# A change to a kernel

A Trainium2 kernel in raw Bass. Each change is traced through the code before it is run; then its result is given, and at the end why.

## The inputs

From the reference program:

~~~python
kernel_name = 'mk_adaln_d2_jaxref_r8_e0b873'
~~~

The reference program's inputs, by name, type and shape:

~~~text
L0_attn_x: float32 [2, 1024, 512]
L0_attn_wq_a: float32 [128, 512]
L0_attn_q_a_ln_w: float32 [128]
L0_attn_wq_b: float32 [4096, 128]
L0_attn_wkv_a: float32 [96, 512]
L0_attn_kv_a_ln_w: float32 [32]
L0_attn_wkv_b: float32 [6144, 32]
L0_attn_wo: float32 [512, 4096]
L0_ffn_W_base: float32 [512, 512]
L0_ffn_b_base: float32 [512]
L0_ffn_W_router: float32 [8, 512]
L0_ffn_b_router: float32 [8]
L0_ffn_lora_A: float32 [8, 512, 16]
L0_ffn_lora_B: float32 [8, 16, 512]
L0_c: float32 [2, 512]
L0_wmod: float32 [512, 3072]
L1_attn_wq: float32 [512, 512]
L1_attn_wk: float32 [512, 16]
L1_attn_wv: float32 [512, 16]
L1_attn_wo: float32 [512, 512]
L1_ffn_W_base: float32 [512, 512]
L1_ffn_b_base: float32 [512]
L1_ffn_enc0: float32 [32, 512]
L1_ffn_enc1: float32 [8, 512]
L1_ffn_coefs0: float32 [3, 512, 32]
L1_ffn_coefs1: float32 [3, 512, 8]
L1_ffn_mask0: bool [3, 512, 32]
L1_ffn_mask1: bool [3, 512, 8]
L1_c: float32 [2, 512]
L1_wmod: float32 [512, 3072]
~~~

## The kernel

This version passes the check below. Parts that the changes do not touch are left out, as marked.

~~~python
import math
from contextlib import ExitStack
import numpy as np
import concourse.bass as bass
from concourse import mybir
F32 = mybir.dt.float32
F32R = mybir.dt.float32r
U8 = mybir.dt.uint8
I32 = mybir.dt.int32
ALU = mybir.AluOpType
ACT = mybir.ActivationFunctionType
AX_X = mybir.AxisListType.X
P = 128
B, S, D = 2, 1024, 512
C = D // P
H = 32
NOPE, ROPE, VD, LAT = 64, 64, 128, 32
RH = ROPE // 2
QA = 128
HD = 16
G = 4
NG = H // G
TILES = S // P
HALF = 512
E, R = 8, 16
# ... lines 26 to 32 left out
LOWEST = -3.0e38
BELOW = -1.0e38
KR = LAT + ROPE
MR = KR
CREDIT = 64
def at(n):
    return n + CREDIT
def semaphores(ctx, nc, prefix, names):
    return {name: ctx.enter_context(nc.semaphore(prefix + name)) for name in names.split()}
def words(ap):
    return ap.bitcast(F32)
def apart(eng, passed):
    eng.sem_inc(passed)
def in_pairs(eng, first, last, body):
    if last - first >= 4:
        with eng.Fori(0, (last - first) // 2) as i:
            for slot in (0, 1):
                body(i * 2 + (first + slot), slot, i + first // 2)
    else:
        for k in range(first, last):
            body(k, k % 2, k // 2)
def modulation(nc, name, c_t, wmod, mod_t, gates):
    with ExitStack() as ctx:
        sb = lambda n, s, d=F32: ctx.enter_context(nc.sbuf_tensor(name + n, s, d))
# ... lines 57 to 63 left out
        gps = ctx.enter_context(nc.psum_tensor(name + "gps", [P, 4, D], F32))
        cps = ctx.enter_context(nc.psum_tensor(name + "cps", [P, D], F32))
        KIND = (0, 1, 3, 4)
        GATE = (2, 5)
        with nc.Block() as block:
            @block.sync
            def _(sp):
                sp.dma_start(cin[:], c_t).then_inc(s["c_in"], 16)
                for part, arrived in ((GATE[0], "gate_a_in"), (GATE[1], "gate_b_in"), *((part, "cols_in") for part in KIND)):
                    sp.dma_start(w[:, :, part * D:(part + 1) * D],
                                 wmod[:, part * D:(part + 1) * D].rearrange("(k p) n -> p k n", p=P)).then_inc(s[arrived], 16)
            @block.scalar
            def _(act):
                act.wait_ge(s["c_in"], 16)
                nc.scalar.activation(ex[:], cin[:], ACT.Exp, scale=-1.0).then_inc(s["exp_done"], 1)
# ... lines 79 to 89 left out
                        nc.vector.tensor_copy(rep[:, b, k, :], silu[:, k, b:b + 1].to_broadcast([P, P])).then_inc(s["spread"], 1)
# ... lines 91 to 129 left out
        sb = lambda n, s, d=F32: ctx.enter_context(nc.sbuf_tensor("jw_" + n, s, d))
# ... lines 131 to 137 left out
        wo = sb("wo", [VD, 2, G, D])
# ... lines 139 to 141 left out
        vps = ctx.enter_context(nc.psum_tensor("jw_vps", [P, 2, 512], F32))
# ... lines 143 to 180 left out
            def _(dve):
                dve.wait_ge(s["small_in"], 80)
                nc.vector.tensor_scalar(wq[:, :, 1:3, :], rope[:], lnw[:, 0:1], SCALE0, ALU.mult, ALU.mult).then_inc(s["rope_done"], 1)
                dve.wait_ge(s["lat_psum"], 1)
                for c in range(2):
                    nc.vector.tensor_scalar(wq[:, 4 * c:4 * c + 4, 0, :], lps[:, c, :].rearrange("p (g n) -> p g n", n=P),
                                            lnw[:, 0:1], SCALE0, ALU.mult, ALU.mult).then_inc(s["lat_done"], 1)
            @block.scalar
            def _(act):
                for g in range(NG):
                    act.wait_ge(s["vo_psum"], g + 1)
                    if g >= 2:
                        act.wait_ge(vo_out[g % 2], 16 * (g // 2))
                    nc.scalar.activation(vo[:, g % 2, :], vps[:, g % 2, :], ACT.Copy).then_inc(s["vo_done"], 1)
        clear(nc, s)
NORM_SEMS = "stats_done meanvar_done std_done rstd_done xn_done h_psum h_done"
HALVES = 2
TH = TILES // HALVES
def tiles(h):
    return range(TH * h, TH * (h + 1))
def norm_tensors(sb, ps, banks):
    return (sb("st", [P, TILES, 6]), sb("mv", [P, TILES, 2]), sb("sd", [P, 2, TILES, 1]), sb("xn", [P, TILES, D]),
            sb("h_t", [P, TILES, C, P]), ps("hps", [P, banks, C, P]))
def half_stats(nc, dve, s, b, h, st, mv):
    dve.wait_ge(s["stats_done"], at(b * TILES + TH * (h + 1)))
    for n0 in tiles(h):
        nc.vector.bn_aggr(mv[:, n0, :], st[:, n0, :]).then_inc(s["meanvar_done"], 1)
def half_deviation(nc, act, s, b, h, mv, sd, eps):
    act.wait_ge(s["meanvar_done"], at(b * TILES + TH * (h + 1)))
    ts = slice(TH * h, TH * (h + 1))
    nc.scalar.activation(sd[:, 0, ts, :], mv[:, ts, 1:2], ACT.Sqrt, bias=eps[:, 0:1]).then_inc(s["std_done"], 1)
def half_norm(nc, dve, s, b, h, x, mv, sd, xn):
    ts = slice(TH * h, TH * (h + 1))
# ... lines 214 to 216 left out
    for n0 in tiles(h):
# ... lines 218 to 223 left out
        tr = nc.tensor.transpose(hps[:, n0 % banks, c, :], xn[:, n0, c * P:(c + 1) * P], ident[:])
    tr.then_inc(s["h_psum"], 1)
def modulate(nc, act, s, b, n0, hps, banks, h_t, mod_t, kind):
    act.wait_ge(s["h_psum"], at(n0 + b * TILES + 1))
    for c in range(C):
        nc.scalar.activation(h_t[:, n0, c, :], hps[:, n0 % banks, c, :], ACT.Identity, bias=mod_t[:, kind, c, b:b + 1],
                             scale=mod_t[:, kind + 1, c, b:b + 1]).then_inc(s["h_done"], 1)
def clear(nc, *groups):
    with nc.Block() as block:
        @block.sync
        def _(sp):
            for sems in groups:
                for sem in sems.values():
                    sp.sem_clear(sem)
# ... lines 238 to 240 left out
        def _(sp):
            for name, sem in sems.items():
                if "_in" not in name:
                    sp.sem_inc(sem, CREDIT)
# ... lines 245 to 248 left out
        nm = f"la{b}_"
        sb = lambda n, sh, d=F32: ctx.enter_context(nc.sbuf_tensor(nm + n, sh, d))
        ps = lambda n, sh: ctx.enter_context(nc.psum_tensor(nm + n, sh, F32))
        own = semaphores(ctx, nc, nm, "w_in x_in0 x_in1")
# ... lines 253 to 256 left out
        st, mv, sd, xn, h_t, hps = norm_tensors(sb, ps, 2)
# ... lines 258 to 263 left out
        aps = ps("aps", [P, TH, 512])
# ... lines 265 to 268 left out
            def _(sp):
                for h in range(HALVES):
                    sp.dma_start(xt[:, TH * h:TH * (h + 1), :], x_in[b * S + HALF * h:b * S + HALF * (h + 1), :].rearrange("(n p) d -> p n d", p=P)).then_inc(x_in_sem[h], 16)
                    if h == 0:
                        sp.dma_start(w[:], t["w_a"].rearrange("(k p) n -> p k n", p=P)).then_inc(w_in, 16)
# ... lines 274 to 372 left out
UNITS = G * (4 + 8)
QUADS = UNITS // G
RING = 12
BANKS0, BANKS1 = 2, 3
MBANKS = 3
QK = [(qc, kt) for qc in range(2) for kt in range(4 * qc + 4)]
# ... lines 379 to 385 left out
def steps(eng, step):
    step(-2, 0, -1, False, False, True)
    step(-1, 1, -1, False, True, True)
    in_pairs(eng, 0, NG - 2, lambda t, slot, turn: step(t, slot, turn, True, True, True))
    step(NG - 2, 0, NG // 2 - 1, True, True, False)
    step(NG - 1, 1, NG // 2 - 1, True, False, False)
# ... lines 392 to 408 left out
        nm = f"at{b}_"
        sb = lambda n, sh, d=F32: ctx.enter_context(nc.sbuf_tensor(nm + n, sh, d))
        ps = lambda n, sh: ctx.enter_context(nc.psum_tensor(nm + n, sh, F32))
# ... lines 412 to 416 left out
        prob = sb("prob", [P, RING, HALF])
        junk = sb("junk", [P, 2, HALF])
        mxd, mxf = sb("mxd", [P, G, TILES]), sb("mxf", [P, G, TILES // 2])
        mrow = sb("mrow", [G * TILES, P], F32R)
        o_sb, d_sb = sb("o_sb", [P, HALF]), sb("d_sb", [P, HALF])
        scp = [ps(f"scp{i}", [P, HALF]) for i in range(BANKS0)]
        mxp = [ps(f"mxp{i}", [P, HALF]) for i in range(MBANKS)]
        op, dp, pj = ps("op", [P, HALF]), ps("dp", [P, HALF]), ps("pj", [P, HALF])
        q_in, lo_in, m_in, wq_in = (s["q_in0"], s["q_in1"]), (s["lo_in0"], s["lo_in1"]), (s["m_in0"], s["m_in1"]), (s["wq_in0"], s["wq_in1"])
        g0 = b * NG
        MOVES = 16 * 3 * G
# ... lines 428 to 468 left out
                def step(t, slot, turn, scores, maxima, project):
                    t = t + g0
                    for n in range(QUADS):
                        for u in P_AT.get(n, ()) if project else ():
                            if u % 3 == 2:
                                rotate(t + 2, u // 3, slot, turn, maxima)
# ... lines 475 to 477 left out
                def copy_out(t, hf):
                    act.wait_ge(s["pv_done"], at(t * QUADS + (12 if hf else 4)))
                    act.wait_ge(s["out_done"], at(2 * t + hf))
                    nc.scalar.activation(d_sb[:], dp[:], ACT.Copy).then_inc(s["d_copied"], 1)
                    nc.scalar.activation(o_sb[:], op[:], ACT.Copy).then_inc(s["o_copied"], 1)
# ... lines 483 to 561 left out
                            nc.vector.tensor_tensor(mxd[:, :, TILES // 2:TILES], mxd[:, :, TILES // 2:TILES], mxf[:], ALU.max).then_inc(s["mx_joined"], 1)
# ... lines 563 to 582 left out
                    nc.tensor.matmul(out, k.klo[0:KR, ks], qhi[slot][0:KR, j, cols], start=False, stop=True).then_inc(s["sc_ready"], 1)
                def maximum(t, slot, u, j, qt, part):
                    k0 = HALF if qt >= 4 and part == 1 else 0
                    w = HALF if qt >= 4 and part == 0 else max((qt % 4 + 1) * P, 2 * P)
                    pe.wait_ge(s["mx_done"], at(t * UNITS + u + 1 - MBANKS))
                    nc.tensor.matmul(mxp[u % MBANKS][:, 0:w], qhi[slot][0:KR, j, qt * P:(qt + 1) * P], k.khi[0:KR, k0:k0 + w],
                                     start=True, stop=True).then_inc(s["mx_ready"], 1)
# ... lines 590 to 617 left out
                            nc.tensor.transpose(pj[0:G * TILES, 0:P], mxd[:].rearrange("p j q -> p (j q)"), k.ident[:]).then_inc(s["mt_ready"], 1)
# ... lines 619 to 635 left out
OUT_SEMS = " y_psum gated x1_done f_psum biased gated2 x2_done"
# ... lines 637 to 660 left out
    for n0 in range(TILES):
# ... lines 662 to 667 left out
        nm = f"ff{b}_"
        sb = lambda n, sh, d=F32: ctx.enter_context(nc.sbuf_tensor(nm + n, sh, d))
        ps = lambda n, sh: ctx.enter_context(nc.psum_tensor(nm + n, sh, F32))
        own = semaphores(ctx, nc, nm, "wo_in w_in x_in0 x_in1 x_out")
        wo_in, w_in, x_in_sem, x_out_sem = own["wo_in"], own["w_in"], (own["x_in0"], own["x_in1"]), own["x_out"]
        wo = sb("wo", [P, NG, D])
# ... lines 674 to 676 left out
        st, mv, sd, xn, h_t, hps = norm_tensors(sb, ps, 1)
# ... lines 678 to 680 left out
        yps, fps = ps("yps", [P, 2, D]), ps("fps", [P, 2, D])
# ... lines 682 to 778 left out
                    nc.vector.tensor_tensor(sel, eq, cum, ALU.mult).then_inc(s["sel_done"], 1)
# ... lines 780 to 813 left out
def join_feed1(nc, t, w_dram):
    with ExitStack() as ctx:
        sb = lambda n, sh, d=F32: ctx.enter_context(nc.sbuf_tensor("jf_" + n, sh, d))
# ... lines 817 to 820 left out
        gps = ctx.enter_context(nc.psum_tensor("jf_gps", [LOW, D], F32))
# ... lines 822 to 858 left out
def queries1(nc, s, x_in, b, t, k, q_dram):
    with ExitStack() as ctx:
        nm = f"qk{b}_"
        sb = lambda n, sh, d=F32: ctx.enter_context(nc.sbuf_tensor(nm + n, sh, d))
        ps = lambda n, sh: ctx.enter_context(nc.psum_tensor(nm + n, sh, F32))
        own = semaphores(ctx, nc, nm, "w_in keys_in q_out x_in0 x_in1")
        q_out = own["q_out"]
        w_in, keys_in, x_in_sem = own["w_in"], own["keys_in"], (own["x_in0"], own["x_in1"])
        wq, wkv = sb("wq", [P, C, D]), sb("wkv", [P, C, 2 * HD])
        xt = sb("xt", [P, TILES, D])
        st, mv, sd, xn, h_t, hps = norm_tensors(sb, ps, 2)
        kv = sb("kv", [P, TILES, HD])
        k_hi, k_lo = sb("k_hi", [HD, S], F32R), sb("k_lo", [HD, S], F32R)
        qps, vps, tps = ps("qps", [P, 4, HALF]), ps("vps", [P, TILES, 64]), ps("tps", [P, HALF])
        with nc.Block() as block:
            @block.sync
            def _(sp):
                for h in range(HALVES):
                    sp.dma_start(xt[:, TH * h:TH * (h + 1), :], x_in[b * S + HALF * h:b * S + HALF * (h + 1), :].rearrange("(n p) d -> p n d", p=P)).then_inc(x_in_sem[h], 16)
# ... lines 878 to 880 left out
                for h in range(HALVES):
                    for m in range(C):
                        sp.wait_ge(s["qlo_done"], at(C * (h + b * HALVES) + m + 1))
# ... lines 884 to 892 stand in the diff
                def half(h):
                    g = h + b * HALVES
                    for n0 in tiles(h):
                        turn_normed(nc, pe, s, b, n0, xn, k.ident, hps, 2)
                    pe.wait_ge(s["kv_done"], at(g))
                    pe.wait_ge(s["v_done"], at(g))
                    for n0 in tiles(h):
                        pe.wait_ge(s["h_done"], at(C * (n0 + b * TILES + 1)))
                        for c in range(C):
                            mm = nc.tensor.matmul(vps[:, n0, 0:2 * HD], h_t[:, n0, c, :], wkv[:, c, :], start=(c == 0), stop=(c == C - 1))
                    mm.then_inc(s["v_psum"], 1)
                    for m in range(C):
                        pe.wait_ge(s["qlo_done"], at(C * (g - 1) + m + 1))
                        for c in range(C):
                            mm = nc.tensor.matmul(qps[:, m, :], wq[:, c, m * P:(m + 1) * P], h_t[:, TH * h:TH * (h + 1), c, :], start=(c == 0), stop=(c == C - 1))
# ... lines 908 to 910 left out
                    for n0 in tiles(h):
                        tr = nc.tensor.transpose(tps[0:HD, (n0 - TH * h) * P:(n0 - TH * h + 1) * P], kv[:, n0, :], k.ident[:])
# ... lines 913 to 917 left out
            def _(act):
                for h in range(HALVES):
                    half_deviation(nc, act, s, b, h, mv, sd, k.ln_eps)
                for h in range(HALVES):
# ... lines 922 to 924 left out
                    for m in range(C):
                        act.wait_ge(s["q_psum"], at(C * g + m + 1))
                        nc.scalar.activation(k.qp_hi[:, m, HALF * h:HALF * (h + 1)], qps[:, m, :], ACT.Copy, scale=SCALE1).then_inc(s["qhi_done"], 1)
            @block.vector
            def _(dve):
                for h in range(HALVES):
                    dve.wait_ge(x_in_sem[h], 16)
                    for n0 in tiles(h):
                        nc.vector.bn_stats(st[:, n0, :], xt[:, n0, :]).then_inc(s["stats_done"], 1)
                    half_stats(nc, dve, s, b, h, st, mv)
                    half_norm(nc, dve, s, b, h, xt, mv, sd, xn)
                for h in range(HALVES):
# ... lines 937 to 943 stand in the diff
                                                       op0=ALU.mult, op1=ALU.subtract).then_inc(s["qlo_done"], 1)
                    dve.wait_ge(s["k_t_psum"], at(g + 1))
                    nc.vector.tensor_copy(k_hi[:, cols], tps[0:HD, :]).then_inc(s["khi_done"], 1)
# ... lines 947 to 1122 stand in the diff
        sb = lambda n, sh, d=F32: ctx.enter_context(nc.sbuf_tensor(nm + n, sh, d))
        ps = lambda n, sh: ctx.enter_context(nc.psum_tensor(nm + n, sh, F32))
# ... lines 1125 to 1134 stand in the diff
                sp.dma_start(wo[:], t["wo1"].rearrange("(k p) n -> p k n", p=P)).then_inc(wo_in, 16)
                load_x(sp, b, xt, x_in, x_in_sem)
                sp.dma_start(wf[:], w_dram.rearrange("(k p) n -> p k n", p=P)).then_inc(w_in, 16)
                sp.dma_start(bias[:], t["b_base1"]).then_inc(w_in, 16)
# ... lines 1139 to 1158 stand in the diff
                        n = n0 + b * TILES
                        pe.wait_ge(s["h_done"], at(C * n + C))
                        pe.wait_ge(s["biased"], at(n - 1))
                        for c in range(C):
                            mm = nc.tensor.matmul(fps[:, n0 % 2, :], h_t[:, n0, c, :], wf[:, c, :], start=(c == 0), stop=(c == C - 1))
                        mm.then_inc(s["f_psum"], 1)
# ... lines 1165 to 1171 stand in the diff
                normed(0)
                for n0 in range(TH + 2, TILES):
                    project(n0)
                pe.wait_ge(w_in, 32)
                feed(0)
                normed(1)
# ... lines 1178 to 1198 stand in the diff
                    first_residual(nc, dve, s, b, n0, x_in_sem, yps, xt, x1, st, k.gates)
                for n0 in tiles(0):
                    first(n0)
                half_stats(nc, dve, s, b, 0, st, mv)
                half_norm(nc, dve, s, b, 0, x1, mv, sd, xn)
                for n0 in tiles(1):
# ... lines 1205 to 1216 left out
        after = ctx.enter_context(nc.sbuf_tensor("co_after", [P, 3 * P], F32))
        with nc.Block() as block:
            @block.vector
            def _(dve):
                dve.wait_ge(s["ident_done"], 1)
                nc.vector.tensor_copy(k.ident_r[:], k.ident[:]).then_inc(s["rounded"], 1)
                dve.wait_ge(s["after_done"], 1)
                nc.vector.tensor_copy(k.after_r[:], after[:]).then_inc(s["rounded"], 1)
# ... lines 1225 to 1242 left out
def layer0(nc, k, t, x_in, x_mid, scratch):
    with ExitStack() as ctx:
        sb = lambda n, sh, d=F32: ctx.enter_context(nc.sbuf_tensor("l0_" + n, sh, d))
        k.mod_t, k.gates = sb("mod", [P, 4, C, B]), sb("gates", [P, 2, B, D])
        modulation(nc, "m0_", t["c0"], t["wmod0"], k.mod_t, k.gates)
        join_weights(nc, t, scratch["wq0"], scratch["wout0"])
        sa = semaphores(ctx, nc, "a0_", IN0)
        sc = semaphores(ctx, nc, "c0_", FF0)
        st = semaphores(ctx, nc, "t0_", ATT0)
# ... lines 1252 to 1254 left out
        for b in range(B):
            with ExitStack() as inner:
# ... lines 1257 to 1261 left out
                with ExitStack() as first:
# ... lines 1263 to 1266 left out
                    with nc.Block() as block:
                        @block.sync
                        def _(sp):
                            for dst, name in ((k.cos_t, "cos_t"), (k.sin_t, "sin_t"), (k.cos_n, "cos_n"), (k.sin_n, "sin_n"), (k.kv_ln, "kv_ln")):
                                sp.dma_start(dst[:], t[name]).then_inc(sems["table_in"], 16)
                            sp.wait_ge(sems["table_in"], 80)
                        @block.vector
                        def _(dve):
                            nc.vector.memset(k.khi[MR:MR + 1, :].bitcast(F32), 1.0).then_inc(sems["one_row"], 1)
                    clear(nc, sems)
                    latents(nc, sa, x_in, b, t, k)
                attention0(nc, st, k, b, scratch["wq0"])
            feed0(nc, sc, k, b, x_in, scratch["wout0"], t, x_mid)
        clear(nc, sa, sc, st)
# ... lines 1281 to 1311 stand in the diff
    with ExitStack() as ctx:
        sb = lambda n, sh, d=F32: ctx.enter_context(nc.sbuf_tensor(n, sh, d))
        k = Kept()
        k.ident, k.causal, k.ones = sb("ident", [P, P]), sb("causal", [P, HALF]), sb("ones", [P, LAT])
        k.ident_r, k.after_r = sb("ident_r", [P, P], F32R), sb("after_r", [P, 3 * P], F32R)
        k.zeros, k.count, k.ln_eps = sb("zeros", [P, E]), sb("count", [P, E]), sb("ln_eps", [P, 1])
# ... lines 1318 to 1321 left out
def rope_tables():
    base, factor, orig = 10000.0, 128.0, 1024
# ... lines 1324 to 1338 left out
def lay_out(i):
    a = {n: np.asarray(v) for n, v in i.items()}
    col = lambda c: np.ascontiguousarray(c.T.reshape(C, P, B).transpose(1, 0, 2))
    rows = lambda v: np.broadcast_to(v.reshape(1, -1), (P, v.size))
# ... lines 1343 to 1370 left out
SCRATCH = {"wq0": (NG, QA, 3 * P), "wout0": (NG, P, D), "x_mid": (B * S, D), "w_feed1": (D, D), "queries1": (2, C, P, S)}
# ... lines 1372 to 1377 left out
    scratch = {n: nc.dram_tensor(f"scratch_{n}", shape, F32, kind="Internal").ap() for n, shape in SCRATCH.items()}
# ... lines 1379 to 1382 left out
~~~

## The check

Each version is built for the chip and then run in the instruction-level simulator with its race detector on. The run must end, and the outputs must be finite and agree with the reference within bounds. A version can fail by a data race, a semaphore race, a deadlock, NaN or inf, wrong values, a read of memory that it has not written, or a refusal by the build. The simulator fills memory that was never written with NaN and refuses most reads of bytes that still belong to an earlier tile. The race detector takes semaphore waits and drains, with what follows from them, as order. Queue order serves between TensorE's matmuls and transposes, except in the row-tile case below; on another engine it does not order a compute instruction's write after an earlier compute instruction's read, whatever the distance. It also counts as data races, when nothing orders them, two engines on one PSUM bank and 32-partition quadrant, reads included; two matmuls from different row tiles of one tiling mode into one bank and quadrant; and two Pool instructions in which different Q7 cores both read or both write the same 16 partitions, the cores being counted from each operand's start partition. A wait on an engine's compute instruction covers its earlier compute instructions. Most reads of SBUF or PSUM bytes last written under another tensor's name are refused, padding included.

## Change 1, to the kernel above

~~~diff
--- before.py
+++ after.py
@@ -884,9 +884,10 @@
                         for part, src in enumerate((k.qp_hi, k.qp_lo)):
                             sp.dma_start(q_dram[part, m, :, HALF * h:HALF * (h + 1)], words(src[:, m, HALF * h:HALF * (h + 1)])).then_inc(q_out, 16)
                 sp.wait_ge(s["klo_done"], at((b + 1) * HALVES))
-                for blk in range(4):
-                    sp.dma_start(words(k.keys[HD * blk:HD * (blk + 1), :]), words((k_hi, k_lo)[blk % 2][:])).then_inc(keys_in, 16)
-                sp.wait_ge(keys_in, 64)
+                for base in (0, RG):
+                    for blk, src in enumerate((k_hi, k_lo, k_hi)):
+                        sp.dma_start(words(k.keys[base + HD * blk:base + HD * (blk + 1), b, :]), words(src[:])).then_inc(keys_in, 16)
+                sp.wait_ge(keys_in, 16 * 6)
                 sp.wait_ge(q_out, 16 * 2 * HALVES * C)
             @block.tensor
             def _(pe):
@@ -937,7 +938,7 @@
                     g, ts, cols = h + b * HALVES, slice(TH * h, TH * (h + 1)), slice(HALF * h, HALF * (h + 1))
                     dve.wait_ge(s["v_psum"], at(g + 1))
                     nc.vector.tensor_copy(kv[:, ts, :], vps[:, ts, 0:HD]).then_inc(s["kv_done"], 1)
-                    nc.vector.tensor_copy(k.vn[:, ts, 0:HD], vps[:, ts, HD:2 * HD]).then_inc(s["v_done"], 1)
+                    nc.vector.tensor_copy(k.vn[:, b, ts, 0:HD], vps[:, ts, HD:2 * HD]).then_inc(s["v_done"], 1)
                     for m in range(C):
                         dve.wait_ge(s["qhi_done"], at(C * g + m + 1))
                         nc.vector.scalar_tensor_tensor(out=k.qp_lo[:, m, cols], in0=qps[:, m, :], scalar=SCALE1, in1=k.qp_hi[:, m, cols].bitcast(F32),
@@ -947,176 +948,259 @@
                     dve.wait_ge(s["khi_done"], at(g + 1))
                     nc.vector.tensor_tensor(k_lo[:, cols], tps[0:HD, :], k_hi[:, cols].bitcast(F32), ALU.subtract).then_inc(s["klo_done"], 1)
         clear(nc, own)
-M_AT1 = {1: 3, 2: 5, 3: 5, 4: 5, 5: 5, 6: 5, 7: 5, 8: 5, 9: 5, 10: 5}
-ATT1 = ("q_in0 q_in1 m_in0 m_in1 "
-        "passed sc_ready exp_done pv_done u_copied u_turned rd_done out_done mx_ready mx_done mx_joined mt_ready mrow_done")
-def attention1(nc, s, k, b, q_dram):
+RG = 64
+MAXROW = 3 * HD
+STEPS1 = B * NG
+PAIRS = G // 2
+SLOTS1 = 4
+QRING = 6
+QSETS = QUADS * STEPS1
+MX1 = [(j, qt, part) for qt in range(TILES) for part in range(1 + qt // 4) for j in range(G)]
+LEAD = UNITS + 16
+TURN_AT = 9
+DIAGONAL = [n for n, (qc, kt) in enumerate(QK) if kt >= 4 * qc]
+ATT1 = ("q_in0 q_in1 q_in2 q_in3 m_in0 m_in1 m_in2 m_in3 passed sc_ready exp_done sel_done pv_done u_copied mx_ready mx_done mx_joined "
+        "mt_ready mrow_done u_moved sum_out sum_in recip_done recip_out recip_in att_done")
+def max_banks():
+    order = [("max", u) for u in range(LEAD)] + [("turn", 0)]
+    for q in range(QSETS):
+        if q % QUADS == TURN_AT and q // QUADS + 1 < STEPS1:
+            order.append(("turn", q // QUADS + 1))
+        order += [("max", u) for u in range(LEAD + G * q, min(LEAD + G * q + G, UNITS * STEPS1))]
+    return {what: (i % MBANKS, order[i - MBANKS] if i >= MBANKS else None) for i, what in enumerate(order)}
+def attention1(nc, k, q_dram, sums, recips):
     with ExitStack() as ctx:
-        nm = f"as{b}_"
-        sb = lambda n, sh, d=F32: ctx.enter_context(nc.sbuf_tensor(nm + n, sh, d))
-        ps = lambda n, sh: ctx.enter_context(nc.psum_tensor(nm + n, sh, F32))
-        q = k.q_slots
-        prob = sb("prob", [P, RING, HALF])
+        sb = lambda n, sh, d=F32: ctx.enter_context(nc.sbuf_tensor("as_" + n, sh, d))
+        ps = lambda n, sh: ctx.enter_context(nc.psum_tensor("as_" + n, sh, F32))
+        s = semaphores(ctx, nc, "t1_", ATT1)
+        q = [sb(f"q{i}", [P, PAIRS, S], F32R) for i in range(SLOTS1)]
+        prob = sb("prob", [P, QRING * G, HALF])
         junk = sb("junk", [P, 2, HALF])
-        mxd, mxf = sb("mxd", [P, G, TILES]), sb("mxf", [P, G, TILES // 2])
-        mrow = sb("mrow", [G * TILES, P], F32R)
-        u_sb, rd = sb("u_sb", [P, HALF]), sb("rd", [P, 4, G, 1])
-        scp = [ps(f"scp{i}", [P, HALF]) for i in range(BANKS1)]
+        mxd, mxf = sb("mxd", [P, 2, G, TILES]), sb("mxf", [P, 2, G, TILES // 2])
+        mrow = sb("mrow", [G * TILES, 2, P], F32R)
+        u_sb = sb("u_sb", [P, 2, S])
+        den, rec, spread = sb("den", [P, 2, G * S // P]), sb("rec", [P, 2, G * S // P]), sb("spread", [P, S])
+        scp = [ps(f"scp{i}", [P, 2, HALF]) for i in range(2)]
         mxp = [ps(f"mxp{i}", [P, HALF]) for i in range(MBANKS)]
-        op, tp = ps("op", [P, HALF]), ps("tp", [P, 4, G, 2 * HD])
-        mt = mxp[0]
-        q_in, m_in = (s["q_in0"], s["q_in1"]), (s["m_in0"], s["m_in1"])
-        g0 = b * NG
-        MOVES = 16 * 4
-        def steps(eng, step):
-            step(-1, 1, -1, False, True)
-            in_pairs(eng, 0, NG - 2, lambda t, slot, turn: step(t, slot, turn, True, True))
-            step(NG - 2, 0, NG // 2 - 1, True, True)
-            step(NG - 1, 1, NG // 2 - 1, True, False)
+        op = ps("op", [P, HALF])
+        q_in, m_in = [s[f"q_in{i}"] for i in range(SLOTS1)], [s[f"m_in{i}"] for i in range(SLOTS1)]
+        MOVES = 16 * 3 * 2
+        banks = max_banks()
+        place = lambda j: (j % 2) * PAIRS + j // 2
+        def freed(eng, what):
+            before = banks[what][1]
+            if before is not None and before[0] == "max":
+                eng.wait_ge(s["mx_done"], before[1] + 1)
+            if before is not None and before[0] == "turn":
+                eng.wait_ge(s["mrow_done"], before[1] + 1)
+        def selected(t, n):
+            return t * len(DIAGONAL) + DIAGONAL.index(n) + 1
         with nc.Block() as block:
             @block.sync
             def _(sp):
-                def move(t, slot, turn, half):
-                    for blk in range(4):
-                        sp.dma_start(words(q[slot][HD * blk:HD * (blk + 1), :, :]),
-                                     q_dram[blk // 2, bass.ds(turn, 1), HD * G * half:HD * G * (half + 1), :]
-                                     .rearrange("c (j d) s -> d (c j) s", d=HD)).then_inc(q_in[slot], 16)
-                def step(t, slot, turn, scores, maxima):
-                    if maxima:
-                        sp.wait_ge(s["sc_ready"], at((t + g0) * UNITS))
-                        move(t + 1, 1 - slot, turn + slot, 1 - slot)
-                        sp.wait_ge(s["mrow_done"], at(t + g0 + 2))
-                        sp.dma_start(words(q[1 - slot][MR:MR + 1, :, :]), words(mrow[:])).then_inc(m_in[1 - slot], 16)
-                steps(sp, step)
+                def move(t):
+                    slot, c, half = t % SLOTS1, t % NG // 2, t % 2
+                    for jj in range(2):
+                        for blk, part in enumerate((0, 0, 1)):
+                            sp.dma_start(words(q[slot][RG * jj + HD * blk:RG * jj + HD * (blk + 1), :, :]),
+                                         q_dram[t // NG][part, c, HD * G * half:HD * G * (half + 1), :]
+                                         .rearrange("(i jj d) s -> jj d i s", jj=2, d=HD)[jj]).then_inc(q_in[slot], 16)
+                def maxima_row(t):
+                    sp.wait_ge(s["mrow_done"], t + 1)
+                    for jj in range(2):
+                        sp.dma_start(words(q[t % SLOTS1][RG * jj + MAXROW:RG * jj + MAXROW + 1, :, :]),
+                                     words(mrow[jj * G * TILES // 2:(jj + 1) * G * TILES // 2, t % 2, :])).then_inc(m_in[t % SLOTS1], 16)
+                def results(t):
+                    sp.wait_ge(s["u_copied"], 2 * t + 2)
+                    for j in range(G):
+                        r = RG * (t % 2) + HD * j
+                        sp.dma_start(k.att_t[r:r + HD, t // NG, t % NG // 2, :], u_sb[2 * HD * j:2 * HD * j + HD, t % 2, :]).then_inc(s["u_moved"], 16)
+                    sp.dma_start(sums[t], u_sb[HD:P:2 * HD, t % 2, :]).then_inc(s["sum_out"], 16)
+                    sp.wait_ge(s["sum_out"], 16 * (t + 1))
+                    sp.dma_start(den[:, t % 2, :], sums[t].rearrange("j (c e) -> (j c) e", e=G * S // P)).then_inc(s["sum_in"], 16)
+                def reciprocals(t):
+                    sp.wait_ge(s["recip_done"], t + 1)
+                    sp.dma_start(recips[t].rearrange("j (c e) -> (j c) e", e=G * S // P), rec[:, t % 2, :]).then_inc(s["recip_out"], 16)
+                    sp.wait_ge(s["recip_out"], 16 * (t + 1))
+                    if t >= 2:
+                        sp.wait_ge(s["att_done"], t - 1)
+                    for j in range(G):
+                        r = RG * (t % 2) + HD * j
+                        sp.dma_start(spread[r:r + HD, :], recips[t][j:j + 1, :].to_broadcast([HD, S])).then_inc(s["recip_in"], 16)
+                for t in range(3):
+                    move(t)
+                maxima_row(0)
+                for t in range(STEPS1):
+                    if t >= 1:
+                        if t + 3 < STEPS1:
+                            sp.wait_ge(s["sc_ready"], QUADS * PAIRS * t)
+                            move(t + 3)
+                        results(t - 1)
+                    elif t + 3 < STEPS1:
+                        move(t + 3)
+                    if t + 1 < STEPS1:
+                        maxima_row(t + 1)
+                    if t >= 1:
+                        reciprocals(t - 1)
+                results(STEPS1 - 1)
+                reciprocals(STEPS1 - 1)
             @block.scalar
             def _(act):
+                def exps(t, n):
+                    qc, kt = QK[n]
+                    c0 = max(kt - 4 * qc, 0) * P
+                    g = t * QUADS + n
+                    if g >= QRING:
+                        act.wait_ge(s["pv_done"], g - QRING + 1)
+                    for i in range(PAIRS):
+                        p = g * PAIRS + i
+                        act.wait_ge(s["sc_ready"], p + 1)
+                        r = g % QRING * G + 2 * i
+                        nc.scalar.activation(prob[:, r:r + 2, c0:HALF], scp[p % 2][:, :, c0:HALF], ACT.Exp).then_inc(s["exp_done"], 1)
                 def copy_out(t, hf):
-                    act.wait_ge(s["pv_done"], at(t * QUADS + (12 if hf else 4)))
-                    act.wait_ge(s["u_turned"], at(2 * t + hf))
-                    nc.scalar.activation(u_sb[:], op[:], ACT.Copy).then_inc(s["u_copied"], 1)
-                def step(t, slot, turn, scores, maxima):
-                    t = t + g0
+                    act.wait_ge(s["pv_done"], t * QUADS + (12 if hf else 4))
+                    if t >= 2:
+                        act.wait_ge(s["u_moved"], 16 * G * (t - 1))
+                        act.wait_ge(s["sum_out"], 16 * (t - 1))
+                    nc.scalar.activation(u_sb[:, t % 2, HALF * hf:HALF * (hf + 1)], op[:], ACT.Copy).then_inc(s["u_copied"], 1)
+                def maxima_out(t):
+                    act.wait_ge(s["mt_ready"], t + 1)
+                    if t >= 2:
+                        act.wait_ge(m_in[(t - 2) % SLOTS1], 32 * ((t - 2) // SLOTS1 + 1))
+                    nc.scalar.activation(mrow[:, t % 2, :], mxp[banks["turn", t][0]][0:G * TILES, 0:P], ACT.Copy, scale=-1.0).then_inc(s["mrow_done"], 1)
+                maxima_out(0)
+                for t in range(STEPS1):
                     for n in range(QUADS):
-                        qc, kt = QK[n]
-                        if scores:
-                            act.wait_ge(s["pv_done"], at(t * QUADS + n - 2))
-                            for u in range(G * n, G * n + G):
-                                c0 = max(kt - 4 * qc, 0) * P
-                                act.wait_ge(s["sc_ready"], at(t * UNITS + u + 1))
-                                nc.scalar.activation(prob[:, u % RING, c0:HALF], scp[u % BANKS1][:, c0:HALF], ACT.Exp).then_inc(s["exp_done"], 1)
-                        if scores and n == 5:
+                        exps(t, n)
+                        if n == 2 and t >= 1:
+                            copy_out(t - 1, 1)
+                        if n == 6:
                             copy_out(t, 0)
-                    if maxima:
-                        act.wait_ge(s["mt_ready"], at(t + 2))
-                        if scores:
-                            act.wait_ge(m_in[slot], 16 * (turn + b * NG // 2 + 1))
-                        nc.scalar.activation(mrow[:], mt[0:G * TILES, 0:P], ACT.Copy, scale=-1.0).then_inc(s["mrow_done"], 1)
-                    if scores:
-                        copy_out(t, 1)
-                steps(act, step)
+                        if n == TURN_AT and t + 1 < STEPS1:
+                            maxima_out(t + 1)
+                copy_out(STEPS1 - 1, 1)
+            @block.gpsimd
+            def _(pool):
+                def select(t, n):
+                    qc, kt = QK[n]
+                    c0 = max(kt - 4 * qc, 0) * P
+                    g = t * QUADS + n
+                    r = g % QRING * G
+                    pool.wait_ge(s["exp_done"], PAIRS * (g + 1))
+                    pool.affine_select(out=prob[:, r:r + G, c0:c0 + P], in_=prob[:, r:r + G, c0:c0 + P], compare_op=ALU.is_ge, fill=0.0,
+                                       base=0, pattern=[[0, G], [1, P]], channel_multiplier=-1).then_inc(s["sel_done"], 1)
+                def normalise(t):
+                    h = RG * (t % 2)
+                    a = k.att_t[h:h + RG, t // NG, t % NG // 2, :]
+                    pool.wait_ge(s["u_moved"], 16 * G * (t + 1))
+                    pool.wait_ge(s["recip_in"], 16 * G * (t + 1))
+                    nc.gpsimd.tensor_tensor(a, a, spread[h:h + RG, :], ALU.mult).then_inc(s["att_done"], 1)
+                for t in range(STEPS1):
+                    for n in DIAGONAL:
+                        select(t, n)
+                        if n == DIAGONAL[4] and t >= 2:
+                            normalise(t - 2)
+                normalise(STEPS1 - 2)
+                normalise(STEPS1 - 1)
             @block.vector
             def _(dve):
-                def maximum(t, u, j, qt, part):
+                def maximum(u):
+                    t, (j, qt, part) = u // UNITS, MX1[u % UNITS]
                     w = (qt % 4 + 1) * P
-                    if u == 0:
-                        dve.wait_ge(s["mt_ready"], at(t))
-                    dve.wait_ge(s["mx_ready"], at(t * UNITS + u + 1))
+                    if u % UNITS == 0 and t >= 2:
+                        dve.wait_ge(s["mt_ready"], t - 1)
+                    tile = mxp[banks["max", u][0]]
+                    dve.wait_ge(s["mx_ready"], u + 1)
                     if qt >= 4 and part == 0:
-                        nc.vector.reduce_max(mxf[:, j, qt - 4:qt - 3], mxp[u % MBANKS][:], AX_X).then_inc(s["mx_done"], 1)
+                        nc.vector.reduce_max(mxf[:, t % 2, place(j), qt - 4:qt - 3], tile[:], AX_X).then_inc(s["mx_done"], 1)
                     else:
-                        dve.wait_ge(s["mx_done"], at(t * UNITS + u - 1))
+                        if u >= 2:
+                            dve.wait_ge(s["mx_done"], u - 1)
                         apart(dve, s["passed"])
-                        nc.vector.tensor_tensor_reduce(out=junk[:, u % 2, 0:w], in0=mxp[u % MBANKS][:, 0:w], in1=k.causal[:, HALF - w:HALF],
+                        nc.vector.tensor_tensor_reduce(out=junk[:, u % 2, 0:w], in0=tile[:, 0:w], in1=k.causal[:, HALF - w:HALF],
                                                        scale=1.0, scalar=LOWEST, op0=ALU.add, op1=ALU.max,
-                                                       accum_out=mxd[:, j, qt:qt + 1]).then_inc(s["mx_done"], 1)
-                def finish(t, hf):
-                    m = 2 * (t + g0) + hf
-                    dve.wait_ge(s["u_turned"], at(m + 1))
-                    dve.wait_ge(s["out_done"], at(m))
-                    nc.vector.reciprocal(rd[:], tp[:, :, :, HD:HD + 1]).then_inc(s["rd_done"], 1)
-                    dve.wait_ge(s["rd_done"], at(m + 1))
-                    nc.vector.tensor_tensor(k.att[:, 4 * hf:4 * hf + 4, bass.ds(t * G * HD, G * HD)].rearrange("p q (j d) -> p q j d", j=G),
-                                            tp[:, :, :, 0:HD], rd[:].to_broadcast([P, 4, G, HD]), ALU.mult).then_inc(s["out_done"], 1)
-                def step(t, slot, turn, scores, maxima):
-                    for n in range(QUADS):
-                        for kind, *piece in work(n, M_AT1, scores, maxima, ()):
-                            if kind == "max":
-                                maximum(t + g0 + 1, *piece)
-                        if scores and n == 7:
-                            finish(t, 0)
-                        if maxima and n == max(M_AT1):
-                            dve.wait_ge(s["mx_done"], at((t + g0 + 2) * UNITS))
-                            nc.vector.tensor_tensor(mxd[:, :, TILES // 2:TILES], mxd[:, :, TILES // 2:TILES], mxf[:], ALU.max).then_inc(s["mx_joined"], 1)
-                    if scores:
-                        finish(t, 1)
-                steps(dve, step)
+                                                       accum_out=mxd[:, t % 2, place(j), qt:qt + 1]).then_inc(s["mx_done"], 1)
+                    if u % UNITS == UNITS - 1:
+                        late = mxd[:, t % 2, :, TILES // 2:TILES]
+                        dve.wait_ge(s["mx_done"], u + 1)
+                        nc.vector.tensor_tensor(late, late, mxf[:, t % 2], ALU.max).then_inc(s["mx_joined"], 1)
+                def reciprocal(t):
+                    dve.wait_ge(s["sum_in"], 16 * (t + 1))
+                    if t >= 2:
+                        dve.wait_ge(s["recip_out"], 16 * (t - 1))
+                    nc.vector.reciprocal(rec[:, t % 2, :], den[:, t % 2, :]).then_inc(s["recip_done"], 1)
+                for u in range(LEAD):
+                    maximum(u)
+                for g in range(QSETS):
+                    for u in range(LEAD + G * g, min(LEAD + G * g + G, UNITS * STEPS1)):
+                        maximum(u)
+                    if g % QUADS == 8 and g >= QUADS:
+                        reciprocal(g // QUADS - 1)
+                reciprocal(STEPS1 - 1)
             @block.tensor
             def _(pe):
-                def score(t, slot, n, j):
+                def score(t, n, i):
                     qc, kt = QK[n]
-                    u = G * n + j
+                    p = (t * QUADS + n) * PAIRS + i
                     c0 = min(max(kt - 4 * qc, 0) * P, HALF - 2 * P)
-                    diag = kt >= 4 * qc
-                    out = scp[u % BANKS1][:, c0:HALF]
-                    pe.wait_ge(s["exp_done"], at(t * UNITS + u + 1 - BANKS1))
-                    mm = nc.tensor.matmul(out, k.keys[:, kt * P:(kt + 1) * P], q[slot][:, j, HALF * qc + c0:HALF * (qc + 1)], start=True, stop=not diag)
-                    if diag:
-                        first = P if kt % 4 < 3 else 0
-                        mm = nc.tensor.matmul(out[:, 0:2 * P], k.ident_r[:], k.after_r[:, first:first + 2 * P], start=False, stop=True)
+                    if p >= 2:
+                        pe.wait_ge(s["exp_done"], p - 1)
+                    for jj in range(2):
+                        rows = slice(RG * jj, RG * jj + MAXROW + 1)
+                        mm = nc.tensor.matmul(scp[p % 2][:, jj, c0:HALF], k.keys[rows, t // NG, kt * P:(kt + 1) * P],
+                                              q[t % SLOTS1][rows, i, HALF * qc + c0:HALF * (qc + 1)], start=True, stop=True)
                     mm.then_inc(s["sc_ready"], 1)
-                def maximum(t, slot, u, j, qt, part):
+                def maximum(u):
+                    t, (j, qt, part) = u // UNITS, MX1[u % UNITS]
                     k0 = HALF if qt >= 4 and part == 1 else 0
                     w = HALF if qt >= 4 and part == 0 else max((qt % 4 + 1) * P, 2 * P)
-                    pe.wait_ge(s["mx_done"], at(t * UNITS + u + 1 - MBANKS))
-                    nc.tensor.matmul(mxp[u % MBANKS][:, 0:w], q[slot][0:KR, j, qt * P:(qt + 1) * P], k.keys[0:KR, k0:k0 + w],
-                                     start=True, stop=True).then_inc(s["mx_ready"], 1)
+                    rows = slice(RG * (j % 2), RG * (j % 2) + MAXROW)
+                    if u % UNITS == 0:
+                        pe.wait_ge(q_in[t % SLOTS1], MOVES * (t // SLOTS1 + 1))
+                    freed(pe, ("max", u))
+                    nc.tensor.matmul(mxp[banks["max", u][0]][:, 0:w], q[t % SLOTS1][rows, j // 2, qt * P:(qt + 1) * P],
+                                     k.keys[rows, t // NG, k0:k0 + w], start=True, stop=True).then_inc(s["mx_ready"], 1)
+                def turn_maxima(t):
+                    pe.wait_ge(s["mx_joined"], t + 1)
+                    freed(pe, ("turn", t))
+                    nc.tensor.transpose(mxp[banks["turn", t][0]][0:G * TILES, 0:P], mxd[:, t % 2].rearrange("p j q -> p (j q)"),
+                                        k.ident[:]).then_inc(s["mt_ready"], 1)
                 def values(t, n):
                     qc, kt = QK[n]
                     c0 = max(kt - 4 * qc, 0) * P
-                    pe.wait_ge(s["exp_done"], at(t * UNITS + G * n + G))
-                    if kt == 0:
-                        pe.wait_ge(s["u_copied"], at(2 * t + qc))
+                    g = t * QUADS + n
+                    pe.wait_ge(s["exp_done"], PAIRS * (g + 1))
+                    if n in DIAGONAL:
+                        pe.wait_ge(s["sel_done"], selected(t, n))
+                    if kt == 0 and 2 * t + qc > 0:
+                        pe.wait_ge(s["u_copied"], 2 * t + qc)
                     for j in range(G):
-                        mm = nc.tensor.matmul(op[2 * HD * j:2 * HD * (j + 1), c0:HALF], k.vn[:, kt, :], prob[:, (G * n + j) % RING, c0:HALF],
+                        mm = nc.tensor.matmul(op[2 * HD * j:2 * HD * (j + 1), c0:HALF], k.vn[:, t // NG, kt, :], prob[:, g % QRING * G + j, c0:HALF],
                                               start=(kt == 0), stop=(kt == 4 * qc + 3))
                     mm.then_inc(s["pv_done"], 1)
-                def turn_out(t, hf):
-                    pe.wait_ge(s["u_copied"], at(2 * t + hf + 1))
-                    pe.wait_ge(s["out_done"], at(2 * t + hf))
-                    for i in range(4):
-                        tr = nc.tensor.transpose(tp[:, i, :, :].rearrange("p j d -> p (j d)"), u_sb[:, i * P:(i + 1) * P], k.ident[:])
-                    tr.then_inc(s["u_turned"], 1)
-                def turn_maxima(t):
-                    pe.wait_ge(s["mx_joined"], at(t + 1))
-                    pe.wait_ge(s["mrow_done"], at(t))
-                    nc.tensor.transpose(mt[0:G * TILES, 0:P], mxd[:].rearrange("p j q -> p (j q)"), k.ident[:]).then_inc(s["mt_ready"], 1)
-                def step(t, slot, turn, scores, maxima):
-                    t, turn = t + g0, turn + b * NG // 2
-                    for n in range(QUADS + 2):
-                        if scores and n == 0:
-                            pe.wait_ge(q_in[slot], MOVES * (turn + 1))
-                            pe.wait_ge(m_in[slot], 16 * (turn + 1))
-                        for kind, *piece in work(n, M_AT1, scores, maxima, ()):
-                            if kind == "score":
-                                score(t, slot, n, piece[0])
-                            if kind == "max":
-                                if piece[0] == 0:
-                                    pe.wait_ge(q_in[1 - slot], MOVES * (turn + slot + 1))
-                                    pe.wait_ge(s["mrow_done"], at(t + 1))
-                                maximum(t + 1, 1 - slot, *piece)
-                            if kind == "values":
-                                if piece[0] == 0 and n == QUADS - 1 and maxima:
-                                    turn_maxima(t + 1)
-                                if piece[0] == 0:
-                                    values(t, n - 2)
-                        if scores and n == 7:
-                            turn_out(t, 0)
-                    if maxima and not scores:
+                for u in range(LEAD):
+                    maximum(u)
+                turn_maxima(0)
+                for g in range(QSETS):
+                    t, n = divmod(g, QUADS)
+                    if n == TURN_AT and t + 1 < STEPS1:
                         turn_maxima(t + 1)
-                    if scores:
-                        turn_out(t, 1)
-                steps(pe, step)
-FF1 = (NORM_SEMS + OUT_SEMS + " at_psum at_done")
+                    if n == 0:
+                        pe.wait_ge(m_in[t % SLOTS1], 32 * (t // SLOTS1 + 1))
+                    mine = range(LEAD + G * g, min(LEAD + G * g + G, UNITS * STEPS1))
+                    for u in mine[:2]:
+                        maximum(u)
+                    score(t, n, 0)
+                    for u in mine[2:]:
+                        maximum(u)
+                    score(t, n, 1)
+                    if g % 2 and g >= 3:
+                        values(*divmod(g - 3, QUADS))
+                        values(*divmod(g - 2, QUADS))
+                for g in (QSETS - 2, QSETS - 1):
+                    values(*divmod(g, QUADS))
+        clear(nc, s)
+FF1 = (NORM_SEMS + OUT_SEMS)
 def feed1(nc, s, k, b, x_in, w_dram, t, x_out):
     with ExitStack() as ctx:
         nm = f"fg{b}_"
@@ -1125,10 +1209,9 @@
         own = semaphores(ctx, nc, nm, "wo_in w_in x_in0 x_in1 x_out")
         wo_in, w_in, x_in_sem, x_out_sem = own["wo_in"], own["w_in"], (own["x_in0"], own["x_in1"]), own["x_out"]
         wo, wf, bias = sb("wo", [P, C, D]), sb("wf", [P, C, D]), sb("bias", [P, D])
-        a_t = sb("a_t", [P, 2, C, P])
         xt, x1 = sb("xt", [P, TILES, D]), sb("x1", [P, TILES, D])
         st, mv, sd, xn, h_t, hps = norm_tensors(sb, ps, 2)
-        yps, fps, aps = ps("yps", [P, 2, D]), ps("fps", [P, 2, D]), ps("aps", [P, 2, C, P])
+        yps, fps = ps("yps", [P, 2, D]), ps("fps", [P, 2, D])
         with nc.Block() as block:
             @block.sync
             def _(sp):
@@ -1139,20 +1222,11 @@
                 store_x(sp, s, b, xt, x_out, x_out_sem)
             @block.tensor
             def _(pe):
-                def turn(n0):
-                    n = n0 + b * TILES
-                    pe.wait_ge(s["at_done"], at(n - 1))
-                    for c in range(C):
-                        tr = nc.tensor.transpose(aps[:, n0 % 2, c, :], k.att[:, n0, c * P:(c + 1) * P], k.ident[:])
-                    tr.then_inc(s["at_psum"], 1)
                 def project(n0):
                     n = n0 + b * TILES
-                    if n0 + 1 < TILES:
-                        turn(n0 + 1)
-                    pe.wait_ge(s["at_done"], at(n + 1))
                     pe.wait_ge(s["gated"], at(n - 1))
                     for c in range(C):
-                        mm = nc.tensor.matmul(yps[:, n0 % 2, :], a_t[:, n0 % 2, c, :], wo[:, c, :], start=(c == 0), stop=(c == C - 1))
+                        mm = nc.tensor.matmul(yps[:, n0 % 2, :], k.att_t[:, b, c, n0 * P:(n0 + 1) * P], wo[:, c, :], start=(c == 0), stop=(c == C - 1))
                     mm.then_inc(s["y_psum"], 1)
                 def feed(h):
                     for n0 in tiles(h):
@@ -1165,7 +1239,6 @@
                 def normed(h):
                     for n0 in tiles(h):
                         turn_normed(nc, pe, s, b, n0, xn, k.ident, hps, 2)
-                turn(0)
                 pe.wait_ge(wo_in, 16)
                 for n0 in range(TH + 2):
                     project(n0)
@@ -1178,21 +1251,10 @@
                 feed(1)
             @block.scalar
             def _(act):
-                def copy_att(n0):
-                    n = n0 + b * TILES
-                    act.wait_ge(s["at_psum"], at(n + 1))
-                    act.wait_ge(s["y_psum"], at(n - 1))
-                    nc.scalar.activation(a_t[:, n0 % 2, :, :], aps[:, n0 % 2], ACT.Copy).then_inc(s["at_done"], 1)
-                for n0 in range(TH + 2):
-                    copy_att(n0)
-                half_deviation(nc, act, s, b, 0, mv, sd, k.ln_eps)
-                copy_att(TH + 2)
-                for n0 in tiles(0):
-                    modulate(nc, act, s, b, n0, hps, 2, h_t, k.mod_t, 2)
-                copy_att(TH + 3)
-                half_deviation(nc, act, s, b, 1, mv, sd, k.ln_eps)
-                for n0 in tiles(1):
-                    modulate(nc, act, s, b, n0, hps, 2, h_t, k.mod_t, 2)
+                for h in range(HALVES):
+                    half_deviation(nc, act, s, b, h, mv, sd, k.ln_eps)
+                    for n0 in tiles(h):
+                        modulate(nc, act, s, b, n0, hps, 2, h_t, k.mod_t, 2)
             @block.vector
             def _(dve):
                 def first(n0):
@@ -1281,31 +1343,33 @@
 def layer1(nc, k, t, x_in, out, scratch):
     with ExitStack() as ctx:
         sb = lambda n, sh, d=F32: ctx.enter_context(nc.sbuf_tensor("l1_" + n, sh, d))
+        dram = lambda n, sh: nc.dram_tensor("l1_" + n, sh, F32, kind="Internal").ap()
         k.mod_t, k.gates = sb("mod", [P, 4, C, B]), sb("gates", [P, 2, B, D])
         modulation(nc, "m1_", t["c1"], t["wmod1"], k.mod_t, k.gates)
         join_feed1(nc, t, scratch["w_feed1"])
         sa = semaphores(ctx, nc, "a1_", IN1)
         sc = semaphores(ctx, nc, "c1_", FF1)
-        st = semaphores(ctx, nc, "t1_", ATT1)
-        for s in (sa, sc, st):
+        for s in (sa, sc):
             prime(nc, s)
-        k.att = sb("att", [P, TILES, D])
-        k.vn = sb("vn", [P, TILES, 2 * HD])
-        k.keys = sb("keys", [KR + 1, S], F32R)
-        k.q_slots = [sb(f"q{i}", [KR + 1, G, S], F32R) for i in range(2)]
+        k.att_t = sb("att_t", [P, B, C, S])
+        k.vn = sb("vn", [P, B, TILES, 2 * HD])
+        k.keys = sb("keys", [P, B, S], F32R)
         k.qp_hi, k.qp_lo = sb("qp_hi", [P, C, S], F32R), sb("qp_lo", [P, C, S], F32R)
-        filled = ctx.enter_context(nc.semaphore("l1_filled"))
+        own = semaphores(ctx, nc, "l1_", "filled ones_in")
         with nc.Block() as block:
             @block.vector
             def _(dve):
-                nc.vector.memset(k.vn[:, :, HD:2 * HD], 1.0).then_inc(filled, 1)
-                nc.vector.memset(k.keys[4 * HD:KR, :].bitcast(F32), 0.0).then_inc(filled, 1)
-                nc.vector.memset(k.keys[MR:MR + 1, :].bitcast(F32), 1.0).then_inc(filled, 1)
-                for q in k.q_slots:
-                    nc.vector.memset(q[4 * HD:KR, :, :].bitcast(F32), 0.0).then_inc(filled, 1)
+                nc.vector.memset(k.vn[:, :, :, HD:2 * HD], 1.0).then_inc(own["filled"], 1)
+            @block.sync
+            def _(sp):
+                for base in (0, RG):
+                    sp.dma_start(words(k.keys[base + MAXROW:base + MAXROW + 1, :, :]), k.ones[:, 0:B * S // P]).then_inc(own["ones_in"], 16)
+                sp.wait_ge(own["ones_in"], 32)
+        queries = (scratch["queries1"], dram("queries_b", (2, C, P, S)))
         for b in range(B):
-            queries1(nc, sa, x_in, b, t, k, scratch["queries1"])
-            attention1(nc, st, k, b, scratch["queries1"])
+            queries1(nc, sa, x_in, b, t, k, queries[b])
+        attention1(nc, k, queries, dram("sums", (STEPS1, G, S)), dram("recips", (STEPS1, G, S)))
+        for b in range(B):
             feed1(nc, sc, k, b, x_in, scratch["w_feed1"], t, out)
 def build(nc, t, out, scratch, upto=9):
     nc.disable_value_cache = True
~~~

### Trace

**1. Hunks in order.**
- queries1 SP: six key DMAs into k.keys rows base+16·blk of plane b, with keys_in waited at 96.
- queries1 DVE: v goes to k.vn[:, b].
- attention1 is rewritten as one pass over 16 steps, with unprimed semaphores. It has four q slots, prob of 24 rows, two-bank scp, mxp×3, op, two-slot mxd/mxf/mrow/u_sb/den/rec and spread. It uses the DRAM tensors sums and recips, and Pool does select and normalise.
- feed1: a_t, aps, turn and copy_att go, and project reads k.att_t.
- layer1: att_t, vn and keys are enlarged, the ones rows come by DMA, there are two query scratch tensors, and attention runs once between the loops.

**2. Space.** PSUM: scp takes 2×2 banks, mxp 3 and op 1, which is 8 of 8. SBUF in attention: q 32 KiB, prob 48, junk 4, u_sb 8, spread 4, mrow 1, att_t 32, vn 2, keys 8, qp 32, gates 8 and a few more, near 185 KiB. That is well under about 208 KiB, apart from the unprinted residents.

**3. Are the key and query rows all written before use?** Keys rows 0–47 and 64–111 hold hi, lo, hi. Rows 48 and 112 get [1,2,1024] = 2048 words from k.ones[:, 0:16], 128×16 = 2048. Query rows hold hi, hi, lo, and row 48 or 112 gets mrow: 16 rows × 128 = 2048 = [1,2,1024]. Matmuls read rows 0–48 and 64–112, so rows 49–63 and 113–127 are never read. The place order (j%2)·2 + j//2 agrees with jj·16 + i·8 + qt. All operands are covered.

**4. Row tiles and banks.** score(jj=0) uses rows from 0 and bank 0 of scp; jj=1 uses rows from 64 and bank 1. Reuse of scp[p%2] waits `exp_done, p - 1`, so pair p−2 was read. Max banks: entry i takes bank i%3. u=3 waits mx_done≥1, turn 0 is entry 64 and waits for max 61 (mx_done≥62), and entry 67 (max 66) waits mrow_done≥1. PE issues in the same order as `max_banks`, so no two row tiles meet in one bank.

**5. Maxima timing.** Turn t+1 at n=9 of step t needs units to 48(t+2). PE has issued 64+4(12t+9) = 48t+100, above 48t+96. DVE reuses an mxd slot at step t after mt_ready≥t−1, which follows mx_joined, so mxf is covered as well. junk slot u%2 is guarded by mx_done≥u−1. This holds.

**6. Ring of prob.** exps at g waits pv_done≥g−5, so set g−6 was consumed. values waits exp_done 2(g+1), and sel_done on diagonals n = 0–3 and 8–11. PE reads of n=11 (c0=384) match the exp columns; the score fill begins at 256. affine_select keeps column − partition ≥ 0, the causal half. PE runs values two sets at a time, behind by up to three sets, inside a ring of six. There is no cycle: score(g) needs only exps two pairs back, and exps(g) needs values up to g−6.

**7. q slots.** move(t+3) writes slot (t−1)%4 after sc_ready≥24t, all scores of step t−1, and the maxima of t−1 are earlier on PE. A second move into a slot follows PE's wait on q_in for it, and m_in is likewise per slot. No wait on q_in or m_in can be met by another transfer.

**8. sum_in, sum_out, recip_out.** SP waits for sum_out and recip_out itself. The next sum_in DMA follows SP's `recip_done` wait, which DVE reaches only after its sum_in wait. Closed.

**9. u_moved.** results(t) issues four DMAs, each +16, and SP does not wait on them. Its wait on sum_out covers another DMA only; the Trainium skill's DMA page states that completion is not FIFO per issuing engine. The readers are ACT, `act.wait_ge(s["u_moved"], 16 * G * (t - 1))`, and Pool, `16 * G * (t + 1)`. Can results(1) increment before results(0) has landed? results(1) waits u_copied≥4. That is copy_out(1,1), and at t=1 `if t >= 2` skips the u_moved wait. No Pool normalise is reached before step 2, and reciprocals(0) has no att_done wait. So none of these orders the completion of results(0) before the issue of results(1).

**10. First wait affected.** copy_out(2,0) runs at step 2, n=6, with u_moved≥64. results(1) was released at step 2, n=2. Both groups add to one semaphore. The wait is meant to protect u_sb slot 0. The DMA page warns that two DMAs in flight on one semaphore can satisfy a wait before the earlier one has landed. In a middle step, results(t−1) is preceded by all values of step t−1, hence by normalise(t−3) and u_moved≥64(t−2); that chain alone is one group short of 64(t−1).

**11. recip_in.** normalise(t) waits 64(t+1). reciprocals(t+1) waits att_done≥t, which is normalise(t−1) only. That wait does not order group t+1 after group t. The concern is the same, though the spread halves differ.

**12. Pool neighbours.** At step 3, select(3,8) on partitions 0–127 is followed by normalise(1), whose operands start at 64. Counted from each start, partitions 64–79 belong to core 4 in the first and core 0 in the second. normalise(1) waits u_moved and recip_in, neither of which follows select(3,8), and there is no sel_done wait. Under the check's Pool rule this is a data race as well, one step later. normalise(15) at the end is covered, since results(15) follows every select.

**13. feed1.** project reads k.att_t, finished by normalise before the Block ends. The removed at_done waits guarded a_t and aps only. yps is guarded by `gated`. The ACT order of deviation then modulate, half by half, matches PE normed(0), feed(0), normed(1). No cycle is seen in the printed lines.

**14. Weighing.** Space, shapes, banks and values hold. Two doubts remain. The doubt about the shared DMA semaphore u_moved (then recip_in) comes first, at step 2. The Pool core overlap comes at step 3. On typical timing the values would still be right, so the failure depends on the detector. The forecast is a semaphore race, with a data race on Pool as the next candidate.

Verdict before the run: it fails with a semaphore race (chance of passing: 24 in 100).

### Result

The version produced NaN or inf.

~~~text
NonfiniteError: dt.float32@as_scp0_set:[[1024, 128], [1, 1024]]_acted has 42 nonfinite elements, 0.03204345703125%
~~~

## Trying a fix

The 42 nonfinite elements are 0.03204 percent of 128 × 1024, one pair of score banks (`as_scp0`) after `ACT.Exp`. The change drops the `k.after_r` matmul and masks with `affine_select` after the exponential. Row maxima still cover causal keys only, so a diagonal score above its maximum by about 88 likely overflows, as at query 0, which has one causal key; the later fill cannot prevent that. The repair is to mask before `Exp`. The mask matmul, in its own full-height mode, does so without another engine on scp. Then `select` and `sel_done` go as redundant, and with them step 12's Pool overlap. For the doubts of steps 9 to 11, SP waits for the previous `u_moved` and `recip_in` groups before issuing more.

~~~diff
--- before.py
+++ after.py
@@ -959,6 +959,5 @@
 LEAD = UNITS + 16
 TURN_AT = 9
-DIAGONAL = [n for n, (qc, kt) in enumerate(QK) if kt >= 4 * qc]
-ATT1 = ("q_in0 q_in1 q_in2 q_in3 m_in0 m_in1 m_in2 m_in3 passed sc_ready exp_done sel_done pv_done u_copied mx_ready mx_done mx_joined "
+ATT1 = ("q_in0 q_in1 q_in2 q_in3 m_in0 m_in1 m_in2 m_in3 passed sc_ready exp_done pv_done u_copied mx_ready mx_done mx_joined "
         "mt_ready mrow_done u_moved sum_out sum_in recip_done recip_out recip_in att_done")
 def max_banks():
@@ -994,6 +993,4 @@
             if before is not None and before[0] == "turn":
                 eng.wait_ge(s["mrow_done"], before[1] + 1)
-        def selected(t, n):
-            return t * len(DIAGONAL) + DIAGONAL.index(n) + 1
         with nc.Block() as block:
             @block.sync
@@ -1013,4 +1010,6 @@
                 def results(t):
                     sp.wait_ge(s["u_copied"], 2 * t + 2)
+                    if t >= 1:
+                        sp.wait_ge(s["u_moved"], 16 * G * t)
                     for j in range(G):
                         r = RG * (t % 2) + HD * j
@@ -1025,4 +1024,6 @@
                     if t >= 2:
                         sp.wait_ge(s["att_done"], t - 1)
+                    if t >= 1:
+                        sp.wait_ge(s["recip_in"], 16 * G * t)
                     for j in range(G):
                         r = RG * (t % 2) + HD * j
@@ -1082,12 +1083,4 @@
             @block.gpsimd
             def _(pool):
-                def select(t, n):
-                    qc, kt = QK[n]
-                    c0 = max(kt - 4 * qc, 0) * P
-                    g = t * QUADS + n
-                    r = g % QRING * G
-                    pool.wait_ge(s["exp_done"], PAIRS * (g + 1))
-                    pool.affine_select(out=prob[:, r:r + G, c0:c0 + P], in_=prob[:, r:r + G, c0:c0 + P], compare_op=ALU.is_ge, fill=0.0,
-                                       base=0, pattern=[[0, G], [1, P]], channel_multiplier=-1).then_inc(s["sel_done"], 1)
                 def normalise(t):
                     h = RG * (t % 2)
@@ -1097,10 +1090,5 @@
                     nc.gpsimd.tensor_tensor(a, a, spread[h:h + RG, :], ALU.mult).then_inc(s["att_done"], 1)
                 for t in range(STEPS1):
-                    for n in DIAGONAL:
-                        select(t, n)
-                        if n == DIAGONAL[4] and t >= 2:
-                            normalise(t - 2)
-                normalise(STEPS1 - 2)
-                normalise(STEPS1 - 1)
+                    normalise(t)
             @block.vector
             def _(dve):
@@ -1149,5 +1137,8 @@
                         rows = slice(RG * jj, RG * jj + MAXROW + 1)
                         mm = nc.tensor.matmul(scp[p % 2][:, jj, c0:HALF], k.keys[rows, t // NG, kt * P:(kt + 1) * P],
-                                              q[t % SLOTS1][rows, i, HALF * qc + c0:HALF * (qc + 1)], start=True, stop=True)
+                                              q[t % SLOTS1][rows, i, HALF * qc + c0:HALF * (qc + 1)], start=True, stop=kt < 4 * qc)
+                        if kt >= 4 * qc:
+                            first = P if kt % 4 < 3 else 0
+                            mm = nc.tensor.matmul(scp[p % 2][:, jj, c0:c0 + 2 * P], k.ident_r[:], k.after_r[:, first:first + 2 * P], start=False, stop=True)
                     mm.then_inc(s["sc_ready"], 1)
                 def maximum(u):
@@ -1171,6 +1162,4 @@
                     g = t * QUADS + n
                     pe.wait_ge(s["exp_done"], PAIRS * (g + 1))
-                    if n in DIAGONAL:
-                        pe.wait_ge(s["sel_done"], selected(t, n))
                     if kt == 0 and 2 * t + qc > 0:
                         pe.wait_ge(s["u_copied"], 2 * t + qc)
~~~

Masked scores now reach `Exp` hugely negative and become zero, as in the passing kernel. Each new SP wait orders the next group's increments after those already counted; neither wait depends on a later SP transfer, and no storage is added. The new risk is the mask matmul accumulating after a 64-row tile: the check objects within one tiling mode, but its handling of mixed modes is untested here. A fault hidden behind the early NaN could also appear, in normalisation or feed1. Chance of passing: 72 in 100.

The patched version deadlocked.

~~~text
DeadlockException: Deadlock detected!
simulate(): machine quiescent with 42 timeline(s) still parked — deadlock:
  core 0 I-20595: parked on SemWait { wait: SyncWait { sync_type: semaphore, id: 203, ant_name: Some("t1_mrow_done"), wait_mode: sem_ge_imm, wait_value: Some(2), wait_reg: None }, receive_overhead_ns: 0 }
  core 0 I-21056: parked on SemWait { wait: SyncWait { sync_type: semaphore, id: 211, ant_name: Some("t1_sc_ready"), wait_mode: sem_ge_imm, wait_value: Some(20), wait_reg: None }, receive_overhead_ns: 8 }
  core 0 I-21058: parked on DeviceAcquire { device: Engine { engine: Activation, component: WAIT_STAGE }, role: OTHER, parts: DeviceParts { mask: 65535, mode: 0 } }
  core 0 I-21060: parked on DeviceAcquire { device: Engine { engine: Activation, component: WAIT_STAGE }, role: OTHER, parts: DeviceParts { mask: 65535, mode: 0 } }
[cut]
~~~

### A second try, on top of the first

The run no longer reports NaN; a deadlock that it hid now shows. ACT waits `t1_sc_ready` ≥ 20, pair 19, the second score of set 9. Before that score PE issues maximum 102. With turns 0 and 1 in `max_banks`, that maximum is entry 104 and takes the bank of entry 101, turn 1, so `freed` waits `mrow_done` ≥ 2, the value at which another printed timeline, `maxima_row(1)`, is parked. ACT raises it only in `maxima_out(1)`, placed after `exps(0, 9)`, which needs pair 19. That closes the cycle. The message is cut, but these two waits determine it. The fault is the change's ACT order. Since PE issues turn t+1 before either score of set 9, ACT must run `maxima_out(t + 1)` before `exps(t, 9)`; PE's bank schedule can stay.

~~~diff
--- before.py
+++ after.py
@@ -1073,4 +1073,6 @@
                 for t in range(STEPS1):
                     for n in range(QUADS):
+                        if n == TURN_AT and t + 1 < STEPS1:
+                            maxima_out(t + 1)
                         exps(t, n)
                         if n == 2 and t >= 1:
@@ -1078,6 +1080,4 @@
                         if n == 6:
                             copy_out(t, 0)
-                        if n == TURN_AT and t + 1 < STEPS1:
-                            maxima_out(t + 1)
                 copy_out(STEPS1 - 1, 1)
             @block.gpsimd
~~~

`maxima_out(t + 1)` then needs only the turn, whose maxima end at unit 48t + 95, while PE has issued through 48t + 99 by set 8. The reused row slot was sent two steps earlier. PE gets `mrow_done` before its second score, so the cycle opens at every step. The order adds no storage or counts. What remains at risk is code the run has not reached: later steps, the last reciprocals, and feed1. Chance of passing: 73 in 100.

The patched version passed the check.

The run confirms masking before `Exp` and the earlier `maxima_out`; it was not made on a chip. Both faults are cured, at the cost of masking on Pool. It does not prove the added `u_moved` and `recip_in` waits alone. The second cause reads a printed wait as "`maxima_row(1)`"; the message names only semaphore and value, and PE's `freed` wait has both too. The lines that fill `after`, from which `k.after_r` is copied, and `k.causal` are left out; that they hold the mask is read from their names and uses, and fits both passing versions.

## Why change 1 failed

The maximum subtracted for each query is causal: DVE adds `k.causal` before the max, and `mrow` carries it negated into the score. Before the change the `k.after_r` matmul bounded what `ACT.Exp` received. The check's rule decides: no NaN or inf in an activation's result, even where a later fill would remove it.

The second fault breaks another rule: an engine takes its stream in order, so nothing that a wait needs may stand behind that wait's own dependents. Before the change ACT also copied the row after the step's last exponential, but PE first waited for that row's `mrow_done` in the next step, when it had issued every score that the copy stood behind.

On a chip the infinities would likely be overwritten by `fill=0.0`, because `values` waits `sel_done`, and would then harm nothing. The cycle does not depend on timing and would hang a chip too. Neither was run there.

The trace in hindsight. Step 6 has one gap and one false sentence. It took "affine_select keeps column − partition ≥ 0, the causal half" as closing the mask, which is true of the kept half, and never asked what `ACT.Exp` receives beforehand; step 14 then declared that values hold. Its "There is no cycle" looked at scores, exponentials and values only, and left out the maxima that PE issues between two scores. Step 4 had listed the `mrow_done` wait after turn 0, the same kind of wait that closes the cycle after turn 1.

Steps 9 to 11 leave out SP's waits in `reciprocals`: `recip_done`, which follows DVE's wait on `sum_in`, and `recip_out` stand between one group and the next. No run reported a race on `u_moved` or `recip_in`. The first stopped at the NaN, and the patched version already held the added waits; the forecast of a semaphore race was not borne out.

Step 12's Pool overlap, `select(3,8)` with `normalise(1)`, follows the stated rule. The patched version lacks it: `select` is gone, and consecutive `normalise` calls use partitions 0–63 and 64–127. The overflow came first, as a matter of values on any schedule.

To carry over. When a causal mask moves from before an exponential to after it, check whether the subtracted maximum covers the masked entries. If it is a causal maximum, the unmasked future scores can overflow before the select discards them. When rotating banks tie two streams together, walk every engine's order through the bank waits as well.
